# A change to a kernel

A Trainium2 kernel in Tile. Each change is traced through the code before it is run; then its result is given, and at the end why.

## The inputs

From the reference program:

~~~python
kernel_name = 'mk_conv_seq_d4_conv_nchw128_f8d26d'
~~~

The reference program's inputs, by name, type and shape:

~~~text
x: float32 [2, 128, 64, 64]
L0_conv_gn_w: float32 [128]
L0_conv_gn_b: float32 [128]
L0_conv_w_qkv: float32 [384, 128]
L0_conv_b_qkv: float32 [384]
L0_conv_w_proj: float32 [128, 128]
L0_conv_b_proj: float32 [128]
L1_conv_cv1_w: float32 [64, 128, 3, 3]
L1_conv_cv1_g: float32 [64]
L1_conv_cv1_b: float32 [64]
L1_conv_conv0_w: float32 [128, 64, 9, 9]
L1_conv_conv0_g: float32 [128]
L1_conv_conv0_b: float32 [128]
L1_conv_offx_w: float32 [18, 64, 3, 3]
L1_conv_offx_b: float32 [18]
L1_conv_offx_g: float32 [18]
L1_conv_offx_beta: float32 [18]
L1_conv_dscx_w: float32 [128, 64, 9]
L1_conv_dscx_b: float32 [128]
L1_conv_gnx_g: float32 [128]
L1_conv_gnx_b: float32 [128]
L1_conv_offy_w: float32 [18, 64, 3, 3]
L1_conv_offy_b: float32 [18]
L1_conv_offy_g: float32 [18]
L1_conv_offy_beta: float32 [18]
L1_conv_dscy_w: float32 [128, 64, 9]
L1_conv_dscy_b: float32 [128]
L1_conv_gny_g: float32 [128]
L1_conv_gny_b: float32 [128]
L1_conv_fuse_w: float32 [128, 384, 1, 1]
L1_conv_fuse_g: float32 [128]
L1_conv_fuse_b: float32 [128]
L2_conv_w1: float32 [128, 128, 3, 3]
L2_conv_b1: float32 [128]
L2_conv_w2: float32 [128, 128, 3, 3]
L2_conv_b2: float32 [128]
L3_conv_ln_w: float32 [128]
L3_conv_ln_b: float32 [128]
L3_conv_W_in: float32 [512, 128]
L3_conv_conv_w: float32 [256, 1, 4]
L3_conv_conv_b: float32 [256]
L3_conv_W_xp: float32 [40, 256]
L3_conv_W_dt: float32 [256, 8]
L3_conv_b_dt: float32 [256]
L3_conv_A_log: float32 [256, 16]
L3_conv_Dp: float32 [256]
L3_conv_W_out: float32 [128, 256]
L3_conv_W_fuse: float32 [128, 512]
L3_conv_b_fuse: float32 [128]
~~~

## The kernel

This version passes the check below. Parts that the changes do not touch are left out, as marked.

~~~python
from contextlib import ExitStack
import numpy as np
import concourse.bass as bass
import concourse.tile as tile
from concourse import mybir
from concourse.masks import make_identity
from concourse._compat import with_exitstack
F32 = mybir.dt.float32
F16 = mybir.dt.float16
BF16 = mybir.dt.bfloat16
F32R = mybir.dt.float32r
I32 = mybir.dt.int32
AF = mybir.ActivationFunctionType
ALU = mybir.AluOpType
AX = mybir.AxisListType
PSUM = bass.MemoryType.PSUM
P = 128
NB = 2
HW = 64
L = HW * HW
BLK = 512
NBLK = L // BLK
RB = BLK // HW
NH = 4
CH = P // NH
K9 = 9
KC = K9 // 2
HP = HW + 2
H8 = HW + 2 * KC
N_STATE = 16
DTR = 8
VEC = [
# ... lines 33 to 39 left out
VI = {n: i for i, n in enumerate(VEC)}
class Ctx:
    pass
def interior(g, b, r0=0, rows=HW):
    return g.xa[:, b, 1 + r0 : 1 + r0 + rows, 1 : 1 + HW]
def columns(g, b, w0, n):
    return g.xa[:, b, 1 : 1 + HW, 1 + w0 : 1 + w0 + n].rearrange("p h w -> p w h")
def img(t):
    return t.rearrange("p (r w) -> p r w", w=HW)
def vec(g, name):
    i = VI[name]
    return g.vecs[:, i : i + 1]
def group_affine(g, sm, ps_tile, mv, grp, gamma, beta, eps, unbias):
    nc = g.nc
    nc.tensor.matmul(ps_tile[:, 0:1], grp, mv[:, 0:1], start=True, stop=True)
    mg = sm.tile([P, 1], F32, name="ga_mg")
    nc.vector.tensor_copy(mg, ps_tile[:, 0:1])
    dm = sm.tile([P, 1], F32, name="ga_dm")
    nc.vector.tensor_sub(dm, mv[:, 0:1], mg)
    vt = sm.tile([P, 1], F32, name="ga_vt")
    nc.vector.scalar_tensor_tensor(vt, dm, dm, mv[:, 1:2], ALU.mult, ALU.add)
    nc.tensor.matmul(ps_tile[:, 1:2], grp, vt, start=True, stop=True)
    sd = sm.tile([P, 1], F32, name="ga_sd")
    nc.scalar.activation(sd, ps_tile[:, 1:2], AF.Sqrt, bias=eps, scale=unbias)
    rs = sm.tile([P, 1], F32, name="ga_rs")
    nc.vector.reciprocal(rs, sd)
    sc = sm.tile([P, 1], F32, name="ga_sc")
    nc.vector.tensor_mul(sc, rs, gamma)
    tm = sm.tile([P, 1], F32, name="ga_tm")
    nc.vector.tensor_mul(tm, mg, sc)
    sh = sm.tile([P, 1], F32, name="ga_sh")
    nc.vector.tensor_sub(sh, beta, tm)
    return sc, sh
def flat(ap):
    return ap.rearrange("p r w -> p (r w)")
def layer0(g, I):
    nc, tc = g.nc, g.tc
    with ExitStack() as ctx:
        w = ctx.enter_context(tc.tile_pool(name="l0w", bufs=1))
        dr = ctx.enter_context(tc.tile_pool(name="l0dr", bufs=1, space=bass.MemoryType.DRAM))
        wv = w.tile([P, P], F32, name="wv")
        nc.scalar.dma_start(wv, I["wvT"])
        bv = w.tile([P, P], F32, name="bv")
        nc.scalar.dma_start(bv, I["bv"].partition_broadcast(P))
        wp3 = w.tile([96, NH, P], F32, name="wp3")
        nc.scalar.dma_start(wp3, I["wproj3"])
        flag = w.tile([1, 1], I32, name="flag")
        qd = [dr.tile([P, L], F32, name=f"qd{b}") for b in range(NB)]
        kd = [dr.tile([P, L], F32, name=f"kd{b}") for b in range(NB)]
        with ExitStack() as pctx:
            pw = pctx.enter_context(tc.tile_pool(name="l0pw", bufs=1))
            sm = pctx.enter_context(tc.tile_pool(name="l0psm", bufs=2))
            cp = pctx.enter_context(tc.tile_pool(name="l0cp", bufs=3))
            psq = pctx.enter_context(tc.tile_pool(name="l0psq", bufs=3, space=PSUM))
            psg = pctx.enter_context(tc.tile_pool(name="l0psg", bufs=2, space=PSUM))
            wqk = pw.tile([P, 4, P], F32, name="wqk")
            nc.scalar.dma_start(wqk, I["wqkT"])
            grp = pw.tile([P, P], F32, name="grp")
            nc.scalar.dma_start(grp, I["grp_mod"])
            hsel = pw.tile([P, NH], F32, name="hsel")
            nc.scalar.dma_start(hsel, I["hsel"])
            top = pw.tile([P, NB, 2, NBLK], F32, name="top")
            for b in range(NB):
                st = sm.tile([P, NBLK, 6], F32, name="st")
                for k in range(NBLK):
                    nc.vector.bn_stats(st[:, k, :], interior(g, b, k * RB, RB).rearrange("p r w -> p r w"))
                mv = sm.tile([P, 2], F32, name="mv")
                nc.vector.bn_aggr(mv, st.rearrange("p k s -> p (k s)"))
                pg = psg.tile([P, BLK], F32, name="pm")
# ... lines 109 to 113 left out
                for k in range(NBLK):
                    cols = slice(k * BLK, (k + 1) * BLK)
                    xv = interior(g, b, k * RB, RB)
                    cs = cp.tile([P, 2, BLK], F32, name="cs")
                    nc.sync.dma_start(cs, I["cossin"][:, :, cols])
                    for j, (n1, dst) in enumerate((("bq", qd[b]), ("bk", kd[b]))):
                        pq = psq.tile([P, 2, BLK], F32, name="pq")
                        for i in range(2):
                            nc.tensor.matmul(pq[:, i, :], wqk[:, 2 * j + i, :], xv, start=True, stop=True)
                        t1 = sm.tile([P, BLK], F32, name="rt1")
                        nc.vector.scalar_tensor_tensor(t1, pq[:, 0, :], vec(g, n1), cs[:, 0, :], ALU.add, ALU.mult)
                        t2 = sm.tile([P, BLK], F32, name="rt2")
                        nc.vector.scalar_tensor_tensor(t2, pq[:, 1, :], vec(g, n1 + "s"), cs[:, 1, :], ALU.add, ALU.mult)
                        t3 = cp.tile([P, BLK], F32, name="rt3")
# ... lines 128 to 130 left out
            t4 = pw.tile([P, NB, 2], F32, name="t4")
            nc.vector.tensor_reduce(t4, top, AX.X, ALU.max)
            nc.vector.tensor_mul(t4, t4, t4)
            pn = psg.tile([P, BLK], F32, name="pm")
# ... lines 135 to 138 left out
            hn = pw.tile([1, NB, 2, NH], F32, name="hn")
            nc.vector.tensor_copy(hn.rearrange("p b j h -> p (b j h)"), pn[0:1, : NB * 2 * NH])
            pr = pw.tile([1, NB, NH], F32, name="pr")
            nc.vector.tensor_mul(pr, hn[:, :, 0, :], hn[:, :, 1, :])
            ok = pw.tile([1, NB, NH], F32, name="ok")
            nc.vector.tensor_scalar(ok, pr, 81.0, None, ALU.is_lt)
            okm = pw.tile([1, 1], F32, name="okm")
# ... lines 146 to 152 left out
def project_v(g, b, wv, bv, v3, sm, ps_tile):
    nc = g.nc
    nc.gpsimd.memset(v3[:, :, :, 3 * CH :], 1.0)
    for k in range(NBLK):
        xf = sm.tile([P, BLK], F32, name="xf")
# ... lines 158 to 163 left out
        v32 = sm.tile([P, 4, NH, CH], F32, name="v32")
# ... lines 165 to 171 left out
        nc.vector.tensor_copy(dst[:, :, :, 0:CH], v32)
        nc.gpsimd.tensor_sub(v32, v32, dst[:, :, :, 0:CH])
        nc.vector.tensor_copy(dst[:, :, :, CH : 2 * CH], v32)
        nc.gpsimd.tensor_sub(dst[:, :, :, 2 * CH : 3 * CH], v32, dst[:, :, :, CH : 2 * CH])
def attend(g, wv, bv, wp3, qd, kd):
    nc, tc = g.nc, g.tc
    NS = L // P
    GR = 2
    with ExitStack() as ctx:
        kp = ctx.enter_context(tc.tile_pool(name="l0kp", bufs=2))
        qp = ctx.enter_context(tc.tile_pool(name="l0qp", bufs=2))
        vp = ctx.enter_context(tc.tile_pool(name="l0vp", bufs=2))
        sm = ctx.enter_context(tc.tile_pool(name="l0asm", bufs=2))
        ep = ctx.enter_context(tc.tile_pool(name="l0ep", bufs=8))
        pss = ctx.enter_context(tc.tile_pool(name="l0pss", bufs=3, space=PSUM))
        psa = ctx.enter_context(tc.tile_pool(name="l0psa", bufs=2, space=PSUM))
        k4, v3, q4 = {}, {}, {}
        def load_k(b):
            k4[b] = kp.tile([P, NH, NS // 4, P], F32, name="k4")
            for h in range(NH):
                src = kd[b][h * CH : (h + 1) * CH, :].rearrange("p (j r m) -> p j r m", r=4, m=P)
                for r in range(4):
                    nc.sync.dma_start(k4[b][r * CH : (r + 1) * CH, h], src[:, :, r, :])
        def load_q(b, h):
            q4[b, h] = qp.tile([P, L], F32, name="q4")
            for r in range(4):
                nc.sync.dma_start(q4[b, h][r * CH : (r + 1) * CH, :], qd[b][h * CH : (h + 1) * CH, :])
        def load_v(b):
            v3[b] = vp.tile([P, NS, NH, P], BF16, name="v3")
            project_v(g, b, wv, bv, v3[b], sm, lambda: pss.tile([P, GR, BLK], F32, name="ps")[:, 0, :])
        def scores(group):
            ps = pss.tile([P, GR, BLK], F32, name="ps")
            for i, (b, h, qb, kb) in enumerate(group):
                rows = slice((kb % 4) * CH, (kb % 4 + 1) * CH)
                nc.tensor.matmul(
                    ps[:, i, :], k4[b][rows, h, kb // 4, :], q4[b, h][rows, qb * BLK : (qb + 1) * BLK],
                    start=True, stop=True,
                )
            e = ep.tile([P, GR, BLK], F16, name="e16")
            n = len(group)
            nc.scalar.activation(e[:, :n, :], ps[:, :n, :], AF.Exp)
            return e
        acc = None
        def weigh(group, e):
            nonlocal acc
            for i, (b, h, qb, kb) in enumerate(group):
                if kb == 0:
                    acc = psa.tile([P, BLK], F32, name="acc")
                nc.tensor.matmul(acc, v3[b][:, kb, h, :], e[:, i, :], start=(kb == 0), stop=(kb == NS - 1))
                if kb == NS - 1:
                    done.append((b, h, qb, normalise(acc)))
        def normalise(acc):
            rec = sm.tile([96, BLK], F32, name="rec")
            nc.vector.reciprocal(rec[0:32], acc[96:128])
            nc.vector.tensor_copy(rec[32:64], rec[0:32])
            nc.vector.tensor_copy(rec[64:96], rec[0:32])
            an = sm.tile([96, BLK], F32, name="an")
            nc.vector.tensor_tensor(an, acc[0:96], rec, ALU.mult)
            return an
        def project(b, h, qb, an):
            pp = pss.tile([P, GR, BLK], F32, name="ps")
            nc.tensor.matmul(pp[:, 0, :], wp3[:, h, :], an, start=True, stop=True)
            xv = interior(g, b, qb * RB, RB)
            if h == 0:
                nc.vector.scalar_tensor_tensor(xv, img(pp[:, 0, :]), vec(g, "b_proj"), xv, ALU.add, ALU.add)
            else:
                nc.vector.tensor_add(xv, xv, img(pp[:, 0, :]))
        units = [
            (b, h, qb, kb) for b in range(NB) for h in range(NH) for qb in range(NBLK) for kb in range(NS)
        ]
        load_k(0)
# ... lines 243 to 245 left out
        held, done = [], []
# ... lines 247 to 267 left out
def attend_any(g, wv, bv, wp3, qd, kd):
    nc, tc = g.nc, g.tc
    NS = L // P
    with ExitStack() as ctx:
        big = ctx.enter_context(tc.tile_pool(name="l0big", bufs=1))
        sm = ctx.enter_context(tc.tile_pool(name="l0sm", bufs=2))
        at = ctx.enter_context(tc.tile_pool(name="l0at", bufs=2))
        pss = ctx.enter_context(tc.tile_pool(name="l0ps2", bufs=2, space=PSUM))
        pst = ctx.enter_context(tc.tile_pool(name="l0pst", bufs=2, space=PSUM))
        pso = ctx.enter_context(tc.tile_pool(name="l0pso", bufs=1, space=PSUM))
        id16 = big.tile([P, P], F16, name="id16")
        nc.vector.tensor_copy(id16, g.ident)
        for b in range(NB):
            qr = big.tile([P, L], F32, name="qr")
            kr = big.tile([P, L], F32, name="kr")
            nc.sync.dma_start(qr, qd[b])
            nc.sync.dma_start(kr, kd[b])
            v3 = big.tile([P, NS, NH, P], BF16, name="v3s")
            project_v(g, b, wv, bv, v3, sm, lambda: pss.tile([P, 2, BLK], F32, name="ps")[:, 0, :])
            def scores(qt, h):
                rows = slice(h * CH, (h + 1) * CH)
                s16 = at.tile([P, L], F16, name="s16")
                mx = sm.tile([P, 4], F32, name="mx")
                for j in range(4):
                    ps = pss.tile([P, 2, BLK], F32, name="ps")
                    for i in range(2):
                        k0 = (2 * j + i) * BLK
                        nc.tensor.matmul(
                            ps[:, i, :],
                            qr[rows, qt * P : (qt + 1) * P],
                            kr[rows, k0 : k0 + BLK],
                            start=True,
                            stop=True,
                        )
                    nc.vector.tensor_scalar(
                        s16[:, j * 2 * BLK : (j + 1) * 2 * BLK],
                        ps.rearrange("p a b -> p (a b)"),
                        1.0, None, ALU.mult, ALU.max, accum_out=mx[:, j : j + 1],
                    )
                nm16 = sm.tile([P, 1], F16, name="nm16")
                with nc.allow_low_precision("the reference's softmax is in float16"):
                    nc.vector.tensor_reduce(nm16, mx, AX.X, ALU.max, negate=True)
                nm = sm.tile([P, 1], F32, name="nm")
                nc.vector.tensor_scalar(nm, nm16, 8.0, None, ALU.add)
                e16 = at.tile([P, L], F16, name="e16s")
                return s16, nm, e16
            for qt in range(NS):
                aT = sm.tile([96, NH, P], F32, name="aT")
                for h in range(NH):
                    s16, nm, e16 = scores(qt, h)
                    nc.scalar.activation(e16, s16, AF.Exp, bias=nm)
                    pt = at.tile([P, NS, P], F16, name="pt")
                    for j in range(4):
                        pp = pst.tile([P, 8, P], F16, name="pp")
# ... lines 322 to 325 left out
                    po = pso.tile([P, P], F32, name="po")
                    for s in range(NS):
                        nc.tensor.matmul(po, v3[:, s, h, :], pt[:, s, :], start=(s == 0), stop=(s == NS - 1))
                    rec = sm.tile([96, P], F32, name="recs")
                    for j in range(3):
                        nc.vector.reciprocal(rec[32 * j : 32 * j + 32], po[96:128])
                    nc.vector.tensor_tensor(aT[:, h, :], po[0:96], rec, ALU.mult)
                pp = pso.tile([P, P], F32, name="pm")
                for h in range(NH):
                    nc.tensor.matmul(pp, wp3[:, h, :], aT[:, h, :], start=(h == 0), stop=(h == NH - 1))
                xv = interior(g, b, qt * 2, 2)
                nc.vector.scalar_tensor_tensor(xv, img(pp), vec(g, "b_proj"), xv, ALU.add, ALU.add)
def layer1(g, I):
    nc, tc = g.nc, g.tc
    with ExitStack() as ctx:
        big = ctx.enter_context(tc.tile_pool(name="l1big", bufs=1))
        sm = ctx.enter_context(tc.tile_pool(name="l1sm", bufs=2))
        hr = big.tile([P, H8, H8], F32, name="hr")
        fu = big.tile([P, NB, L], F32, name="fu")
        cum = big.tile([50, L], F32, name="cum")
        dsw = big.tile([P, 2, K9, P], F32, name="dsw")
        for b in range(NB):
            nc.scalar.dma_start(dsw[64 * b : 64 * b + 64], I["dscT"])
        grp = big.tile([P, P], F32, name="grp1")
        nc.scalar.dma_start(grp, I["grp_div"])
        fw = big.tile([P, 3, P], F32, name="fw")
        nc.scalar.dma_start(fw, I["fuseT"])
        with ExitStack() as actx:
            a = actx.enter_context(tc.tile_pool(name="l1a", bufs=1))
            ps = actx.enter_context(tc.tile_pool(name="l1ps", bufs=2, space=PSUM))
            cw = a.tile([P, 9, 64], F32, name="cw")
            nc.sync.dma_start(cw, I["cv1T"])
            w0 = a.tile([P, 81, P], F32, name="w0")
# ... lines 359 to 361 left out
            ow = a.tile([P, 9, 50], F32, name="ow")
            nc.scalar.dma_start(ow, I["offT"])
            ov = a.tile([50, 3], F32, name="ov")
            nc.scalar.dma_start(ov, I["offv"])
            cmat = a.tile([50, 50], F32, name="cmat")
            nc.scalar.dma_start(cmat, I["cum"])
            ob = a.tile([50, 1], F32, name="ob")
            nc.vector.scalar_tensor_tensor(ob, ov[:, 0:1], ov[:, 1:2], ov[:, 2:3], ALU.mult, ALU.add)
            hz = a.tile([P, H8, H8], F32, name="hz")
            nc.gpsimd.memset(hz, 0.0)
            for k in range(NBLK):
                r0 = k * RB
                pc = ps.tile([P, BLK], F32, name="pc")
                for b in range(NB):
                    for t in range(9):
                        dy, dx = divmod(t, 3)
                        nc.tensor.matmul(
                            pc[64 * b : 64 * b + 64, :],
                            cw[:, t, :],
                            g.xa[:, b, r0 + dy : r0 + dy + RB, dx : dx + HW],
                            start=(t == 0),
                            stop=(t == 8),
                        )
                nc.scalar.activation(
                    hz[:, KC + r0 : KC + r0 + RB, KC : KC + HW], img(pc), AF.Gelu,
                    bias=vec(g, "cv1_b"), scale=vec(g, "cv1_g"),
                )
            lo, hi = KC, KC + HW
            nc.gpsimd.tensor_copy(hr[:, lo:hi, lo:hi], hz[:, lo:hi, lo:hi])
            nc.gpsimd.tensor_copy(hr[:, 0:lo, lo:hi], hz[:, lo : lo + 1, lo:hi].to_broadcast([P, KC, HW]))
            nc.gpsimd.tensor_copy(hr[:, hi:, lo:hi], hz[:, hi - 1 : hi, lo:hi].to_broadcast([P, KC, HW]))
            nc.gpsimd.tensor_copy(hr[:, :, 0:lo], hr[:, :, lo : lo + 1].to_broadcast([P, H8, KC]))
            nc.gpsimd.tensor_copy(hr[:, :, hi:], hr[:, :, hi - 1 : hi].to_broadcast([P, H8, KC]))
            for k in range(NBLK):
                r0 = k * RB
                pc = ps.tile([P, BLK], F32, name="pc")
                for t in range(9):
                    dy, dx = divmod(t, 3)
                    y0, x0 = r0 + KC - 1 + dy, KC - 1 + dx
                    nc.tensor.matmul(
                        pc[:50, :], ow[:, t, :], hz[:, y0 : y0 + RB, x0 : x0 + HW],
                        start=(t == 0), stop=(t == 8),
                    )
                th = sm.tile([50, BLK], F32, name="th")
                nc.scalar.activation(th, pc[:50, :], AF.Tanh, bias=ob, scale=ov[:, 0:1])
                pu = ps.tile([P, BLK], F32, name="pc")
                nc.tensor.matmul(pu[:50, :], cmat, th, start=True, stop=True)
                nc.vector.tensor_copy(cum[:, k * BLK : (k + 1) * BLK], pu[:50, :])
            for k in range(NBLK):
                r0 = k * RB
                acc = [ps.tile([P, BLK], F32, name=f"acc{b}") for b in range(NB)]
                for t in range(81):
                    dy, dx = divmod(t, 9)
                    for b in range(NB):
                        rows = slice(64 * b, 64 * b + 64)
                        nc.tensor.matmul(
                            acc[b], w0[rows, t, :], hz[rows, r0 + dy : r0 + dy + RB, dx : dx + HW],
                            start=(t == 0), stop=(t == 80),
                        )
                for b in range(NB):
                    o = sm.tile([P, BLK], F32, name="osil")
                    nc.scalar.activation(o, acc[b], AF.Silu, bias=vec(g, "conv0_b"), scale=vec(g, "conv0_g"))
                    pf = ps.tile([P, BLK], F32, name="pf")
                    nc.tensor.matmul(pf, fw[:, 0, :], o, start=True, stop=True)
                    nc.vector.tensor_copy(fu[:, b, k * BLK : (k + 1) * BLK], pf)
        with ExitStack() as bctx:
            bp = bctx.enter_context(tc.tile_pool(name="l1b", bufs=1))
            wk = bctx.enter_context(tc.tile_pool(name="l1wk", bufs=4))
            ps = bctx.enter_context(tc.tile_pool(name="l1ps2", bufs=2, space=PSUM))
            sel = bp.tile([50, K9, NB, 64], F32, name="sel")
# ... lines 432 to 438 left out
            dvec = bp.tile([P, K9], F32, name="dvec")
# ... lines 440 to 442 left out
            for di, nm in enumerate(("x", "y")):
                rows = slice(32 * di, 32 * di + 2 * K9)
                oraw = bp.tile([P, NB, L], F32, name="oraw")
                st = sm.tile([P, NB, NBLK, 6], F32, name="st1")
                for k in range(NBLK):
                    r0 = k * RB
                    cols = slice(k * BLK, (k + 1) * BLK)
                    hats = {}
                    for d in sorted(range(-KC, KC + 1), key=lambda d: -abs(d)):
                        hat = bp.tile([50, BLK], F32, name=f"hat{d + KC}")
                        nc.scalar.activation(hat[rows], cum[rows, cols], AF.Abs, bias=dvec[rows, d + KC : d + KC + 1])
                        nc.scalar.activation(hat[rows], hat[rows], AF.Relu, bias=g.one[rows], scale=-1.0)
                        hats[d] = hat
                    acc = [ps.tile([P, BLK], F32, name=f"acd{b}") for b in range(NB)]
                    order = sorted(range(K9), key=lambda t: -abs(t - KC))
                    for t in order:
                        kk = t - KC
                        feat = None
                        for d in range(-abs(kk), abs(kk) + 1):
                            dy, dx = (d, kk) if di == 0 else (kk, d)
                            hv = hr[:, r0 + KC + dy : r0 + KC + dy + RB, KC + dx : KC + dx + HW]
                            if kk == 0:
                                feat = hv
                                break
                            bc = ps.tile([P, BLK], F32, name="bc")
                            nc.tensor.matmul(
                                bc, sel[rows, t].rearrange("p b c -> p (b c)"), hats[d][rows],
                                start=True, stop=True,
                            )
                            if feat is None:
                                feat = wk.tile([P, RB, HW], F32, name="feat")
                                nc.vector.tensor_tensor(feat, img(bc), hv, ALU.mult)
                            else:
                                pd = wk.tile([P, RB, HW], F32, name="pd")
                                nc.vector.tensor_tensor(pd, img(bc), hv, ALU.mult)
                                eng = nc.vector if n_add % 3 == 2 else nc.gpsimd
                                n_add += 1
                                eng.tensor_add(feat, feat, pd)
# ... lines 481 to 486 left out
                    for b in range(NB):
                        nc.scalar.activation(oraw[:, b, cols], acc[b], AF.Identity, bias=vec(g, f"dsc{nm}_b"))
                        nc.vector.bn_stats(st[:, b, k, :], oraw[:, b, cols])
                for b in range(NB):
                    mv = sm.tile([P, 2], F32, name="mv1")
                    nc.vector.bn_aggr(mv, st[:, b].rearrange("p k s -> p (k s)"))
                    pg = ps.tile([P, BLK], F32, name="pf")
                    sc, sh = group_affine(g, sm, pg, mv, grp, vec(g, f"gn{nm}_g"), vec(g, f"gn{nm}_b"), g.eps5, 1.0)
                    for k in range(NBLK):
                        cols = slice(k * BLK, (k + 1) * BLK)
                        o = sm.tile([P, BLK], F32, name="osil2")
                        nc.scalar.activation(o, oraw[:, b, cols], AF.Silu, bias=sh, scale=sc)
                        pf = ps.tile([P, BLK], F32, name="pf")
                        nc.tensor.matmul(pf, fw[:, 1 + di, :], o, start=True, stop=True)
                        nc.vector.tensor_add(fu[:, b, cols], fu[:, b, cols], pf)
            for b in range(NB):
                for k in range(2):
                    cols = slice(k * L // 2, (k + 1) * L // 2)
                    nc.scalar.activation(fu[:, b, cols], fu[:, b, cols], AF.Silu, bias=vec(g, "fuse_b"), scale=vec(g, "fuse_g"))
            for b in range(NB):
                st = sm.tile([P, NBLK, 6], F32, name="st2")
                for k in range(NBLK):
                    nc.vector.bn_stats(st[:, k, :], fu[:, b, k * BLK : (k + 1) * BLK])
                mv = sm.tile([P, 2], F32, name="mv2")
                nc.vector.bn_aggr(mv, st.rearrange("p k s -> p (k s)"))
                nmean = sm.tile([P, 1], F32, name="nmean")
                nc.vector.tensor_scalar(nmean, mv[:, 0:1], -1.0, None, ALU.mult)
                den = sm.tile([P, 1], F32, name="den")
                nc.vector.tensor_scalar(den, mv[:, 1:2], 4.0 * L / (L - 1.0), 4.0e-4, ALU.mult, ALU.add)
                inv = sm.tile([P, 1], F32, name="inv")
                nc.vector.reciprocal(inv, den)
                for k in range(NBLK // 2):
                    cols = slice(k * 2 * BLK, (k + 1) * 2 * BLK)
                    e = sm.tile([P, 2 * BLK], F32, name="gate")
                    nc.scalar.activation(e, fu[:, b, cols], AF.Square, bias=nmean)
                    nc.scalar.activation(e, e, AF.Sigmoid, bias=g.half, scale=inv)
                    nc.vector.tensor_mul(e, e, fu[:, b, cols])
                    xv = interior(g, b, k * 2 * RB, 2 * RB)
                    nc.gpsimd.tensor_add(xv, xv, img(e))
def layer2(g, I):
    nc, tc = g.nc, g.tc
    with ExitStack() as ctx:
        a = ctx.enter_context(tc.tile_pool(name="l2a", bufs=1))
        ps = ctx.enter_context(tc.tile_pool(name="l2ps", bufs=4, space=PSUM))
        ws = []
        for n in (1, 2):
            wt = a.tile([P, 9, P], F32, name=f"w{n}")
            nc.sync.dma_start(wt, I[f"w{n}T"])
            ws.append(wt)
        b23 = a.tile([P, 1], F32, name="b23")
        nc.vector.tensor_scalar(b23, vec(g, "b2"), 1.0 / 3.0, None, ALU.mult)
        ta = a.tile([P, NB, HP, HP], F32, name="ta")
        nc.gpsimd.memset(ta, 0.0)
        for step in range(3):
            for j, (src, wt) in enumerate(((g.xa, ws[0]), (ta, ws[1]))):
                for b in range(NB):
                    for k in range(NBLK):
                        r0 = k * RB
                        pc = ps.tile([P, BLK], F32, name="pc2")
                        for t in range(9):
                            dy, dx = divmod(t, 3)
                            nc.tensor.matmul(
                                pc, wt[:, t, :], src[:, b, r0 + dy : r0 + dy + RB, dx : dx + HW],
                                start=(t == 0), stop=(t == 8),
                            )
                        if j == 0:
                            nc.scalar.activation(
                                ta[:, b, 1 + r0 : 1 + r0 + RB, 1 : 1 + HW], img(pc), AF.Relu, bias=vec(g, "b1")
                            )
                        else:
                            xv = interior(g, b, r0, RB)
                            nc.vector.scalar_tensor_tensor(xv, img(pc), 1.0 / 3.0, xv, ALU.mult, ALU.add)
                            nc.scalar.activation(xv, xv, AF.Relu if step == 2 else AF.Identity, bias=b23)
def layer3(g, I, out):
    nc, tc = g.nc, g.tc
    NJ = 4
    NNG = N_STATE // NJ
    HB = 3
    with ExitStack() as ctx:
        a = ctx.enter_context(tc.tile_pool(name="l3a", bufs=1))
        dr = ctx.enter_context(tc.tile_pool(name="l3dr", bufs=2, space=bass.MemoryType.DRAM))
        psd = ctx.enter_context(tc.tile_pool(name="l3psd", bufs=3, space=PSUM))
        psb = ctx.enter_context(tc.tile_pool(name="l3psb", bufs=2, space=PSUM))
        psy = ctx.enter_context(tc.tile_pool(name="l3psy", bufs=1, space=PSUM))
        psm = ctx.enter_context(tc.tile_pool(name="l3psm", bufs=2, space=PSUM))
        winz = a.tile([P, 2, P], F32, name="winz")
        nc.sync.dma_start(winz, I["winzT"])
        wxp = a.tile([P, 2, 40], F32, name="wxp")
        nc.sync.dma_start(wxp, I["wxpT"])
        wdt = a.tile([40, 2, P], F32, name="wdt")
        nc.sync.dma_start(wdt[32:40], I["wdtT"])
        am = a.tile([P, 2, 4, NNG], F32, name="am")
        nc.sync.dma_start(am, I["alog4"])
        nc.scalar.activation(am, am, AF.Exp)
        nc.vector.tensor_scalar(am, am, -1.0, None, ALU.mult)
        onesm = a.tile([P, P], F32, name="onesm")
        nc.vector.memset(onesm, 1.0 / P)
        mt = a.tile([P, 2, 4, P], F32, name="mt")
        wcs = a.tile([P, 2, 4, P], F32, name="wcs")
        with ExitStack() as sctx:
            st = sctx.enter_context(tc.tile_pool(name="l3st", bufs=1))
            wout = st.tile([P, 2, P], F32, name="wout")
            nc.sync.dma_start(wout, I["wout"])
            wfu = st.tile([P, 4, P], F32, name="wfu")
            nc.sync.dma_start(wfu, I["wfuseT"])
            for hf in range(2):
                pw = psb.tile([P, BLK], F32, name="pbc")
                nc.tensor.matmul(pw, wout[:, hf, :], wfu.rearrange("p d o -> p (d o)"), start=True, stop=True)
                nc.vector.tensor_copy(mt[:, hf].rearrange("p d o -> p (d o)"), pw)
            winx = st.tile([P, 2, P], F32, name="winx")
            nc.sync.dma_start(winx, I["winX"])
            for hf in range(2):
                pw = psb.tile([P, BLK], F32, name="pbc")
                for s in range(4):
                    ws = st.tile([P, P], F32, name="ws", bufs=2)
                    nc.vector.tensor_scalar(ws, winx[:, hf, :], vec(g, f"cw{hf}_{3 - s}"), None, ALU.mult)
                    nc.tensor.transpose(pw[:, s * P : (s + 1) * P], ws, g.ident)
                nc.vector.tensor_copy(wcs[:, hf].rearrange("p s o -> p (s o)"), pw)
        d4 = ctx.enter_context(tc.tile_pool(name="l3d4", bufs=2))
        wk = ctx.enter_context(tc.tile_pool(name="l3wk", bufs=4))
        up = ctx.enter_context(tc.tile_pool(name="l3u", bufs=2))
        ck = ctx.enter_context(tc.tile_pool(name="l3ck", bufs=2))
        sel = a.tile([4 * N_STATE, 2 * NNG, NJ, 32], F32R, name="sel")
        for p0 in (0, 32):
            nc.vector.tensor_copy(
                sel[p0 : p0 + 32].rearrange("p n j c -> p (n j) c"),
                g.ident[p0 : p0 + 32, p0 : p0 + 32].unsqueeze(2).to_broadcast([32, 32, 32]),
            )
        fold = a.tile([P, 32], F32, name="fold")
        for j in range(NJ):
            nc.vector.tensor_copy(fold[32 * j : 32 * j + 32], g.ident[32 * j : 32 * j + 32, 32 * j : 32 * j + 32])
        hl = a.tile([P, 2, NNG, 4, 1], F32, name="hl")
        xns = [a.tile([P, HW + 2 * HB, HW], F32, name=f"xn{b}") for b in range(NB)]
        N = {}
        def ln_mean(b, k):
            N["mean"] = psb.tile([P, BLK], F32, name="pbc")
            nc.tensor.matmul(N["mean"], onesm, interior(g, b, k * RB, RB), start=True, stop=True)
        def ln_square(b, k):
            xc = N["xc"] = ck.tile([P, BLK], F32, name="xc", bufs=1)
            nc.vector.tensor_sub(img(xc), interior(g, b, k * RB, RB), img(N["mean"]))
            N["sq"] = ck.tile([P, BLK], F32, name="sq", bufs=1)
            nc.scalar.activation(N["sq"], xc, AF.Square)
        def ln_var(b, k):
            N["var"] = psb.tile([P, BLK], F32, name="pbc")
            nc.tensor.matmul(N["var"], onesm, N["sq"], start=True, stop=True)
        def ln_scale(b, k):
            nc.scalar.activation(N["sq"], N["var"], AF.Ln, bias=g.eps5)
            nc.scalar.activation(N["sq"], N["sq"], AF.Exp, scale=-0.5)
            nc.gpsimd.tensor_mul(N["xc"], N["xc"], N["sq"])
        def ln_store(b, k):
            xn = xns[b]
            nc.scalar.activation(
                flat(xn[:, HB + k * RB : HB + (k + 1) * RB, :]), N["xc"], AF.Identity, bias=vec(g, "ln_b"), scale=vec(g, "ln_w")
            )
        def columns_halo(b):
            xn = xns[b]
            top, bot = xn[:, 0:HB, :], xn[:, HB + HW :, :]
            nc.gpsimd.tensor_copy(top[:, :, 1:], xn[:, HW : HW + HB, : HW - 1])
            nc.gpsimd.memset(top[:, :, 0:1], 0.0)
            nc.gpsimd.tensor_copy(bot[:, :, : HW - 1], xn[:, HB : 2 * HB, 1:])
            nc.gpsimd.memset(bot[:, :, HW - 1 :], 0.0)
        def rows_halo(b):
            nc.gpsimd.memset(xns[b][:, HB - 1, HW - HB :], 0.0)
            nc.gpsimd.memset(xns[b][:, HB + HW, :HB], 0.0)
        dirs = ((2, True, False), (3, True, True), (0, False, False), (1, False, True))
        blocks = [
            (b, nd, c)
            for b in range(NB)
            for nd in range(4)
            for c in (range(NBLK - 1, -1, -1) if dirs[nd][2] else range(NBLK))
        ]
        NBK = len(blocks)
        S = {}
        def window(blk, shift):
            b, nd, c = blk
            xn = xns[b]
            if dirs[nd][1]:
                r0 = HB - shift
                return xn[:, r0 : r0 + HW, c * RB : (c + 1) * RB].rearrange("p h w -> p w h")
            f0 = HB * HW + c * BLK - shift
            return flat(xn)[:, f0 : f0 + BLK]
        def shaped(blk, t):
            return img(t) if dirs[blk[1]][1] else t
        def conv(i, hf):
            blk = blocks[i]
            sgn = -1 if dirs[blk[1]][2] else 1
            pu = S[i]["pu", hf] = psm.tile([P, BLK], F32, name="pm3")
            for s in range(4):
                nc.tensor.matmul(shaped(blk, pu), wcs[:, hf, s, :], window(blk, sgn * s), start=(s == 0), stop=(s == 3))
        def conv_silu(i):
            u = S[i]["u"] = up.tile([P, 2, BLK], F32, name="u")
            for hf in range(2):
                nc.scalar.activation(u[:, hf, :], S[i].pop(("pu", hf)), AF.Silu, bias=vec(g, f"cb_{hf}"))
            nc.scalar.preload_act_table_set("natural_log_exp_and_others")
        def zproj(i):
            S[i]["pz"] = []
            for hf in range(2):
                pz = psm.tile([P, BLK], F32, name="pm3")
                nc.tensor.matmul(shaped(blocks[i], pz), winz[:, hf, :], window(blocks[i], 0), start=True, stop=True)
                S[i]["pz"].append(pz)
        def zproj_silu(i):
            z = S[i]["z"] = up.tile([P, 2, BLK], F32, name="z", bufs=1)
            for hf, pz in enumerate(S[i].pop("pz")):
                nc.scalar.activation(z[:, hf, :], pz, AF.Silu)
            nc.scalar.preload_act_table_set("natural_log_exp_and_others")
        def xproj(i):
            S[i]["px"] = px = psm.tile([P, BLK], F32, name="pm3")
            for hf in range(2):
                nc.tensor.matmul(px[:40, :], wxp[:, hf, :], S[i]["u"][:, hf, :], start=(hf == 0), stop=(hf == 1))
        def xproj_copy(i):
            px = S[i].pop("px")
            S[i]["xd"] = ck.tile([40, BLK], F32, name="xd", bufs=1)
            nc.scalar.copy(S[i]["xd"][32:40], px[32:40, :])
            bc = S[i]["bc"] = ck.tile([4 * N_STATE, BLK], F32R, name="bc")
            nc.scalar.copy(bc[0:32], px[0:32, :])
            nc.vector.tensor_sub(bc[32:64], px[0:32, :], bc[0:32].bitcast(F32))
        def delta(i):
            S[i]["pdt"] = []
            for hf in range(2):
                pdt = psm.tile([P, BLK], F32, name="pm3")
                nc.tensor.matmul(pdt, wdt[32:40, hf, :], S[i]["xd"][32:40], start=True, stop=True)
                S[i]["pdt"].append(pdt)
        def softplus(i, hf):
            pdt = S[i]["pdt"][hf]
            dd = ck.tile([P, 2, BLK], F32, name="dd")
            e = ck.tile([P, BLK], F32, name="e")
            nc.scalar.activation(e, pdt, AF.Abs, bias=vec(g, f"bdt_{hf}"))
            nc.scalar.activation(dd[:, 0, :], pdt, AF.Relu, bias=vec(g, f"bdt_{hf}"))
            nc.scalar.activation(e, e, AF.Exp, scale=-1.0)
            nc.scalar.activation(e, e, AF.Ln, bias=g.one)
            S[i]["dd", hf] = dd, e
        def spread(i, hf):
            s_ = S[i]
            dd, e = s_.pop(("dd", hf))
            nc.gpsimd.tensor_add(dd[:, 0, :], dd[:, 0, :], e)
            nc.gpsimd.tensor_mul(dd[:, 1, :], dd[:, 0, :], s_["u"][:, hf, :])
            dx = dr.tile([P, 2, BLK], F32, name="dx")
            nc.sync.dma_start(dx, dd)
            dd4 = d4.tile([P, 2, 4, BLK], F32, name="dd4")
# ... lines 726 to 730 left out
        def weights(k):
            i, hf, ng = groups[k]
            s_ = S[i]
            pb = psb.tile([P, BLK], F32, name="pbc")
            nc.tensor.matmul(pb, sel[:, ng].rearrange("p j c -> p (j c)"), s_["bc"], start=True, stop=True)
            if hf == 0:
                pc = psb.tile([P, BLK], F32, name="pbc")
                nc.tensor.matmul(pc, sel[:, NNG + ng].rearrange("p j c -> p (j c)"), s_["bc"], start=True, stop=True)
                s_["pb", ng], s_["pc", ng] = pb, pc
            G[k] = {"pb": pb, "db": wk.tile([P, 4, BLK], F32, name="db")}
        def copies(k, n):
            i, hf, ng = groups[k]
            if hf == 0:
                t = ck.tile([P, BLK], F32, name=f"{n}4_{ng}", bufs=1)
                nc.scalar.copy(t, S[i].pop(("p" + n, ng)))
                S[i][n, ng] = t
        def db_dve(k):
            i, hf, ng = groups[k]
            x, n = G[k], 3
            nc.vector.tensor_tensor(
                x["db"][:, :n, :], x["pb"].unsqueeze(1).to_broadcast([P, n, BLK]), S[i]["d4", hf][:, 1, :n, :], ALU.mult
            )
        def db_pool(k):
            i, hf, ng = groups[k]
            x, n = G[k], 3
            nc.gpsimd.tensor_tensor(
                x["db"][:, n:, :], S[i]["b", ng].unsqueeze(1).to_broadcast([P, 4 - n, BLK]), S[i]["d4", hf][:, 1, n:, :], ALU.mult
            )
        def expo(k, q):
            i, hf, ng = groups[k]
            da = psd.tile([P, BLK], F32, name="da")
            nc.scalar.activation(da, S[i]["d4", hf][:, 0, q, :], AF.Exp, scale=am[:, hf, q, ng : ng + 1])
            G[k]["da", q] = da
        def scan(k, q):
            i, hf, ng = groups[k]
            d0, d1 = G[k].pop(("da", q)), G[k]["db"][:, q, :]
            if dirs[blocks[i][1]][2]:
                d0, d1 = d0[:, ::-1], d1[:, ::-1]
            first = i % NBLK == 0
            nc.vector.tensor_tensor_scan(d1, d0, d1, 0.0 if first else hl[:, hf, ng, q, :], ALU.mult, ALU.add)
        def keep(k):
            i, hf, ng = groups[k]
            last = 0 if dirs[blocks[i][1]][2] else BLK - 1
            nc.scalar.copy(hl[:, hf, ng], G[k]["db"][:, :, last : last + 1])
        def cmul(k):
            i, hf, ng = groups[k]
            for h in range(2):
                v = G[k]["db"][:, 2 * h : 2 * h + 2, :]
                nc.gpsimd.tensor_mul(v, v, S[i]["c", ng].unsqueeze(1).to_broadcast([P, 2, BLK]))
        def sums(k):
            i, hf, ng = groups[k]
            if ng == 0:
                S[i]["y", hf] = psy.tile([P, BLK], F32, name="py")
            for q in range(4):
                nc.tensor.matmul(
                    S[i]["y", hf][32 * q : 32 * q + 32, :], fold, G[k]["db"][:, q, :],
                    start=(ng == 0), stop=(ng == NNG - 1),
                )
            del G[k]
        def gate(i, hf):
            s_ = S[i]
            gt = s_["gt", hf] = ck.tile([P, BLK], F32, name="gt")
            nc.vector.scalar_tensor_tensor(
                gt, s_["u"][:, hf, :], vec(g, f"dp_{hf}"), s_.pop(("y", hf)), ALU.mult, ALU.add
            )
        def gate_z(i, hf):
            gt = S[i]["gt", hf]
            nc.gpsimd.tensor_mul(gt, gt, S[i]["z"][:, hf, :])
        def finish(i):
            b, nd, c = blocks[i]
            s_ = S.pop(i)
            pf = psm.tile([P, BLK], F32, name="pm3")
            for hf in range(2):
                nc.tensor.matmul(pf, mt[:, hf, dirs[nd][0], :], s_["gt", hf], start=(hf == 0), stop=(hf == 1))
            xv = columns(g, b, c * RB, RB) if dirs[nd][1] else interior(g, b, c * RB, RB)
            if nd == 0:
                nc.vector.scalar_tensor_tensor(xv, img(pf), vec(g, "b_fuse"), xv, ALU.add, ALU.add)
            elif nd < 3:
                nc.vector.tensor_add(xv, xv, img(pf))
            else:
                res = ck.tile([P, BLK], F32, name="res", bufs=1)
                nc.vector.tensor_add(img(res), xv, img(pf))
                nc.sync.dma_start(out[b, :, c * BLK : (c + 1) * BLK], res)
        groups = [(i, hf, ng) for i in range(NBK) for hf in range(2) for ng in range(NNG)]
        G = {}
        def begin(i):
            if i < NBK:
                S[i] = {}
                if i % (4 * NBLK) == 0:
                    columns_halo(blocks[i][0])
                if i % (4 * NBLK) == 2 * NBLK:
                    rows_halo(blocks[i][0])
                conv(i, 0)
        def front(i, slot):
            if i < NBK:
                if slot == 0:
                    conv(i, 1)
                elif slot == 1:
                    conv_silu(i)
                    xproj(i)
                elif slot == 2:
                    xproj_copy(i)
                    delta(i)
                elif slot == 3:
                    softplus(i, 0)
                elif slot == 4:
                    spread(i, 0)
                    softplus(i, 1)
                elif slot == 5:
                    spread(i, 1)
            if 0 < i <= NBK and slot == 5:
                zproj(i - 1)
            if 0 < i <= NBK and slot == 6:
                zproj_silu(i - 1)
            if slot == 7:
                begin(i + 1)
        LN = {4: ln_mean, 5: ln_square, 6: ln_var, 7: ln_scale, 8: ln_store}
        def next_norm(i, slot):
            for j, s in ((i, slot), (i - 1, slot + 8)):
                b, k = divmod(j, 4 * NBLK)
                k -= 4 * NBLK - 2 - NBLK
                if j >= 0 and b + 1 < NB and 0 <= k < NBLK and s in LN:
                    LN[s](b + 1, k)
        with tc.manual_schedule():
            nc.scalar.preload_act_table_set("natural_log_exp_and_others")
            for k in range(NBLK):
                for s in LN.values():
                    s(0, k)
            begin(0)
            for slot in range(8):
                front(0, slot)
            weights(0)
            copies(0, "b")
            copies(0, "c")
            db_dve(0)
            db_pool(0)
            units = [(k, q) for k in range(len(groups)) for q in range(4)]
            AHEAD = 2
            for u in range(AHEAD):
                expo(*units[u])
            for k in range(len(groups) + 8):
                i, slot = divmod(k, 8)
                live = k < len(groups)
# ... lines 874 to 906 left out
def body(ctx, tc, I, out, layers=(0, 1, 2, 3), dump=None):
# ... lines 908 to 910 left out
    keep = ctx.enter_context(tc.tile_pool(name="keep", bufs=1))
    g.xa = keep.tile([P, NB, HP, HP], F32, name="xa")
    for b in range(NB):
        nc.sync.dma_start(interior(g, b), I["x"][b].rearrange("c (h w) -> c h w", w=HW))
    for e in (0, HP - 1):
        nc.gpsimd.memset(g.xa[:, :, e, :], 0.0)
        nc.gpsimd.memset(g.xa[:, :, 1 : HP - 1, e], 0.0)
    g.vecs = keep.tile([P, len(VEC)], F32, name="vecs")
    nc.scalar.dma_start(g.vecs, I["vecs"])
    g.ident = keep.tile([P, P], F32, name="ident")
    make_identity(nc, g.ident)
    cst = keep.tile([P, 4], F32, name="cst")
    for i, v in enumerate((1e-6, 1e-5, 1.0, 0.5)):
        nc.vector.memset(cst[:, i : i + 1], v)
    g.eps6, g.eps5, g.one, g.half = (cst[:, i : i + 1] for i in range(4))
    if 0 in layers:
        layer0(g, I)
# ... lines 928 to 933 left out
    else:
        for b in range(NB):
            nc.sync.dma_start(out[b].rearrange("c (h w) -> c h w", w=HW), interior(g, b))
def _constants():
    dh = P // 2
    inv_freq = 1.0 / 10000.0 ** (np.arange(0, dh, 2, dtype=np.float32) / dh)
    f = np.arange(HW, dtype=np.float32)[:, None] * inv_freq[None, :]
    fh = np.broadcast_to(f[:, None, :], (HW, HW, P // 4))
    fw = np.broadcast_to(f[None, :, :], (HW, HW, P // 4))
    freqs = np.concatenate([fh, fw], axis=-1).reshape(L, dh)
    scale = 1.0 / np.sqrt(np.sqrt(CH))
    sign = np.tile(np.array([-1.0, 1.0], np.float32), P // 2)[:, None]
    cossin = scale * np.stack(
        [np.repeat(np.cos(freqs), 2, axis=1).T, sign * np.repeat(np.sin(freqs), 2, axis=1).T], axis=1
    )
# ... lines 949 to 960 left out
def _arrays(i):
# ... lines 962 to 969 left out
    cols = {
        "gn_w": l0["gn_w"], "gn_b": l0["gn_b"], "bq": bq, "bqs": swap(bq), "bk": bk, "bks": swap(bk),
        "b_proj": l0["b_proj"], "cv1_g": two(l1["cv1_g"]), "cv1_b": two(l1["cv1_b"]),
        "b1": l2["b1"], "b2": l2["b2"], "ln_w": l3["ln_w"], "ln_b": l3["ln_b"], "b_fuse": l3["b_fuse"],
    }
    for n in ("conv0_g", "conv0_b", "dscx_b", "gnx_g", "gnx_b", "dscy_b", "gny_g", "gny_b", "fuse_g", "fuse_b"):
# ... lines 976 to 1011 left out
def kernel(**inputs):
# ... lines 1013 to 1016 left out
    for name, a in _arrays(inputs).items():
        arrays[f"in_{name}"] = a
        aps[name] = nc.dram_tensor(f"in_{name}", a.shape, mybir.dt.from_np(a.dtype), kind="ExternalInput").ap()
    out = nc.dram_tensor("out_0", (NB, P, L), F32, kind="ExternalOutput").ap()
# ... lines 1021 to 1025 left out
~~~

## The check

Each version is built for the chip and then run in the instruction-level simulator with its race detector on. The run must end, and the outputs must be finite and agree with the reference within bounds. A version can fail by a data race, a semaphore race, a deadlock, NaN or inf, wrong values, a read of memory that it has not written, or a refusal by the build. The simulator fills memory that was never written with NaN and refuses most reads of bytes that still belong to an earlier tile. Tile gives a tile its slot at its first write; tiles of one tag take their slots in the order in which the code first writes them, while other ready work may be reordered; a deadlock over slots is found when the kernel is built. The race detector takes semaphore waits and drains, with what follows from them, as order. Queue order serves between TensorE's matmuls and transposes, except in the row-tile case below; on another engine it does not order a compute instruction's write after an earlier compute instruction's read, whatever the distance. It also counts as data races, when nothing orders them, two engines on one PSUM bank and 32-partition quadrant, reads included; two matmuls from different row tiles of one tiling mode into one bank and quadrant; and two Pool instructions in which different Q7 cores both read or both write the same 16 partitions, the cores being counted from each operand's start partition. A wait on an engine's compute instruction covers its earlier compute instructions. Most reads of SBUF or PSUM bytes last written under another tensor's name are refused, padding included.

## Change 1, to the kernel above

~~~diff
--- before.py
+++ after.py
@@ -577,8 +577,6 @@
         nc.sync.dma_start(wdt[32:40], I["wdtT"])
         am = a.tile([P, 2, 4, NNG], F32, name="am")
         nc.sync.dma_start(am, I["alog4"])
-        nc.scalar.activation(am, am, AF.Exp)
-        nc.vector.tensor_scalar(am, am, -1.0, None, ALU.mult)
         onesm = a.tile([P, P], F32, name="onesm")
         nc.vector.memset(onesm, 1.0 / P)
         mt = a.tile([P, 2, 4, P], F32, name="mt")
@@ -619,24 +617,24 @@
         xns = [a.tile([P, HW + 2 * HB, HW], F32, name=f"xn{b}") for b in range(NB)]
         N = {}
         def ln_mean(b, k):
-            N["mean"] = psb.tile([P, BLK], F32, name="pbc")
-            nc.tensor.matmul(N["mean"], onesm, interior(g, b, k * RB, RB), start=True, stop=True)
+            N[k, "mean"] = psb.tile([P, BLK], F32, name="pbc")
+            nc.tensor.matmul(N[k, "mean"], onesm, interior(g, b, k * RB, RB), start=True, stop=True)
         def ln_square(b, k):
-            xc = N["xc"] = ck.tile([P, BLK], F32, name="xc", bufs=1)
-            nc.vector.tensor_sub(img(xc), interior(g, b, k * RB, RB), img(N["mean"]))
-            N["sq"] = ck.tile([P, BLK], F32, name="sq", bufs=1)
-            nc.scalar.activation(N["sq"], xc, AF.Square)
+            xc = N[k, "xc"] = ck.tile([P, BLK], F32, name="e")
+            nc.vector.tensor_sub(img(xc), interior(g, b, k * RB, RB), img(N[k, "mean"]))
+            N[k, "sq"] = ck.tile([P, BLK], F32, name="sq")
+            nc.scalar.activation(N[k, "sq"], xc, AF.Square)
         def ln_var(b, k):
-            N["var"] = psb.tile([P, BLK], F32, name="pbc")
-            nc.tensor.matmul(N["var"], onesm, N["sq"], start=True, stop=True)
+            N[k, "var"] = psb.tile([P, BLK], F32, name="pbc")
+            nc.tensor.matmul(N[k, "var"], onesm, N[k, "sq"], start=True, stop=True)
         def ln_scale(b, k):
-            nc.scalar.activation(N["sq"], N["var"], AF.Ln, bias=g.eps5)
-            nc.scalar.activation(N["sq"], N["sq"], AF.Exp, scale=-0.5)
-            nc.gpsimd.tensor_mul(N["xc"], N["xc"], N["sq"])
+            nc.scalar.activation(N[k, "sq"], N[k, "var"], AF.Ln, bias=g.eps5)
+            nc.scalar.activation(N[k, "sq"], N[k, "sq"], AF.Exp, scale=-0.5)
+            nc.gpsimd.tensor_mul(N[k, "xc"], N[k, "xc"], N[k, "sq"])
         def ln_store(b, k):
             xn = xns[b]
             nc.scalar.activation(
-                flat(xn[:, HB + k * RB : HB + (k + 1) * RB, :]), N["xc"], AF.Identity, bias=vec(g, "ln_b"), scale=vec(g, "ln_w")
+                flat(xn[:, HB + k * RB : HB + (k + 1) * RB, :]), N[k, "xc"], AF.Identity, bias=vec(g, "ln_b"), scale=vec(g, "ln_w")
             )
         def columns_halo(b):
             xn = xns[b]
@@ -853,9 +851,12 @@
                     LN[s](b + 1, k)
         with tc.manual_schedule():
             nc.scalar.preload_act_table_set("natural_log_exp_and_others")
-            for k in range(NBLK):
-                for s in LN.values():
-                    s(0, k)
+            nc.scalar.activation(am, am, AF.Exp)
+            nc.vector.tensor_scalar(am, am, -1.0, None, ALU.mult)
+            for t in range(NBLK + 4):
+                for s in (8, 7, 6, 5, 4):
+                    if 0 <= t + 4 - s < NBLK:
+                        LN[s](0, t + 4 - s)
             begin(0)
             for slot in range(8):
                 front(0, slot)
~~~

### Trace

1. The diff in order.
 - `am`'s Exp and its multiply by -1.0 leave the setup after the `alog4` load. Buffer `am` [P, 2, 4, 4], ScalarE then VectorE.
 - The keys of `N` change from `"mean"` to `(k, "mean")`, and likewise for `xc`, `sq` and `var`. Python only.
 - `xc` moves from tag `xc` with `bufs=1` to tag `e` of pool `ck`, which takes the pool's `bufs=2` and is shared with `softplus`.
 - `sq` loses `bufs=1` and so has 2 slots.
 - The `am` pair reappears inside `tc.manual_schedule()`, after the table preload.
 - The prologue over the NBLK = 8 blocks, once one block at a time, becomes a skewed loop of 12 trips that runs stages 8, 7, 6, 5, 4 in that order.

2. Do any readers of `am` come before its new place? The printed reader is `expo`: `nc.scalar.activation(da, ..., AF.Exp, scale=am[:, hf, q, ng : ng + 1])`. It is first called by `expo(*units[u])`, after `front` and `weights`. The moved lines come before the LN loop, so they precede every `expo`. Load to Exp to multiply to `expo` is a chain of accesses to one tile, for which Tile makes the waits. The operands are float32 SBUF on ScalarE and VectorE, as before. This closes.

3. Keys next. For block k, `ln_mean` writes `N[k, "mean"]`, `ln_square` reads it and sets `xc` and `sq`, `ln_var` sets `var`, `ln_scale` reads `var`, `sq` and `xc`, and `ln_store` reads `xc`. The loop calls `LN[s](0, t + 4 - s)`, so stage s of block k runs at trip t = k + s - 4: mean at k, square at k+1, var at k+2, scale at k+3, store at k+4. Every key is set on an earlier trip than the one that reads it. At t = 11 only s = 8 has an index in range (k = 7), so the last block is stored. For b = 1, `next_norm` sets each key again with the same k before reading it. No stale handle is used.

4. Does the skew overrun the two PSUM slots of `pbc`? First writes in code order are: m0 (t=0), m1 (t=1), v0 and m2 (t=2), v1 and m3 (t=3), v2 and m4 (t=4).
 - v0 takes m0's slot; m0's last reader is the square of block 0 at t=1, which is earlier.
 - m2 takes m1's slot; the square of block 1 is at t=2, s=5, ahead of s=4.
 - v1 takes v0's slot; v0's reader, the Ln of block 0, is at t=3, s=7, ahead of s=6.
 - m3 takes m2's slot; the square of block 2 at t=3, s=5 comes first.
 The pattern repeats through a middle trip: at t=6, scale 3 reads v3, then v4 takes its slot, square 5 reads m5, then m6 takes that slot. At the tail, t=9 runs scale 6 ahead of v7, and no mean is left. In code order, every reuse has its release earlier, so PSUM does not block.

5. Now `sq`, with 2 slots. It is written at t = k+1, rewritten at k+3 by Ln and Exp, and last read there by `nc.gpsimd.tensor_mul(N[k, "xc"], N[k, "xc"], N[k, "sq"])`. sq2 is first written at t=3, s=5, and needs sq0's slot. The last read of sq0 is at t=3, s=7, which is issued earlier. Tag `sq` closes with exactly two buffers.

6. Now `xc` on tag `e`. The pool is `tc.tile_pool(name="l3ck", bufs=2)` and the call is `ck.tile([P, BLK], F32, name="e")` with no override, so there are 2 slots. That the name is the tag is seen from `name=f"{n}4_{ng}", bufs=1`: these tiles stay live together in `S` for several groups, one slot each. The lifetime of `xc` runs from the subtraction in `ln_square` (t = k+1) to `ln_store` (t = k+4), one trip longer than that of `sq`.
 - t=1: square 0 writes xc0, slot 0.
 - t=2: square 1 writes xc1, slot 1.
 - t=3: s=8 gives k = -1 and is skipped; s=7 scales block 0; s=6 is var 1; s=5 is square 2, whose `nc.vector.tensor_sub(img(xc), ...)` first-writes xc2. It needs slot 0.
 - t=4: s=8 runs `ln_store(0, 0)`, the last reader of xc0.
 The release of slot 0 therefore stands one trip after the write that needs it.

7. Can the store overtake? `ln_store(0, 0)` is a ScalarE activation. In code order, ahead of it on ScalarE stands the t=3 activation `nc.scalar.activation(N[k, "sq"], xc, AF.Square)` for k=2, which reads xc2. That activation needs the VectorE subtraction into xc2, which needs the release of xc0, which needs the ScalarE store behind it. The Trainium skill's PSUM page states that ScalarE and VectorE queues are strict FIFO, so the chip cannot let the store pass. The cycle is: sub 2 waits for store 0, store 0 stands behind Square 2, Square 2 waits for sub 2.

8. Could the builder instead move the store ahead of Square 2? Its data dependencies would allow that, since it needs only scale 0. The region is under `tc.manual_schedule()`, whose name and use, with stage slots and table preloads placed by hand, indicate that the written order is kept. Its definition is not printed, so this is the one remaining doubt. In the old prologue each block finished its store before the next square, so one `xc` slot sufficed in written order.

9. Sharing of tag `e` later. `softplus` writes `e` at slot 3 and slot 4, and `spread` consumes them at slots 4 and 5. The xc of `next_norm` is written at slot 5 and stored at slot 0 of the next i. xc takes the slot of the first `e`, released by `spread(i, 0)` at slot 4; the next `softplus(i, 0)` at slot 3 follows the earlier `e` and leaves xc's slot alone. The steady state has no comparable demand for three live tiles, though the order of calls within a slot lies in the omitted lines. In the prologue, `front` starts only after all stores.

10. Space and races. `xc`'s 2 KiB slot disappears and `sq` gains 2 KiB, so the pool's total is unchanged. The new orders are between Tile tiles, which carry dependency waits. Nothing here outranks step 7.

11. Forecast: a circular wait over the two slots of tag `e`, first met at square 2 (t=3) and expected to be found while building, since slots are granted then. It is certain if written order is kept, and avoided only if the scheduler hoists `ln_store` past the Square of block 2.

Verdict before the run: it deadlocks (chance of passing: 8 in 100).

### Result

The version deadlocked.

~~~text
DeadlockException: Deadlock detected!
Tile e_43641 (needed by I-43642, InstTensorTensor from kernel.py::624) is waiting for a slot of tag 'e' (without tag= or offset=, a tile's tag is its name) of pool 'l3ck' (bufs=2); all of that tag's slots are held by e_43622, e_43630.
Tile pbc_43645 (needed by I-43646, InstMatmult from kernel.py::621) is waiting for a slot of tag 'pbc' (without tag= or offset=, a tile's tag is its name) of pool 'l3psb' (bufs=2); all of that tag's slots are held by pbc_43634, pbc_43639.
If the tiles on a line above must be live at the same time, raise bufs= for their tag or give some of them another tag.
  line 1022, in kernel: with tile.TileContext(nc) as tc:
~~~

## Trying a fix

Step 6 found this fault: tile e_43641 is the third `xc`, whose `tensor_sub` at line 624 finds tag 'e' of 'l3ck' held by e_43622 and e_43630, blocks 0 and 1. Tile pbc_43645, a mean at line 621, follows. A repair must place `ln_store` of block 0 before square 2 without needing another buffer.

~~~diff
--- before.py
+++ after.py
@@ -854,8 +854,9 @@
             nc.scalar.activation(am, am, AF.Exp)
             nc.vector.tensor_scalar(am, am, -1.0, None, ALU.mult)
-            for t in range(NBLK + 4):
-                for s in (8, 7, 6, 5, 4):
-                    if 0 <= t + 4 - s < NBLK:
-                        LN[s](0, t + 4 - s)
+            for t in range(NBLK + 3):
+                for s in (7, 8, 6, 5, 4):
+                    k = t + 4 - min(s, 7)
+                    if 0 <= k < NBLK:
+                        LN[s](0, k)
             begin(0)
             for slot in range(8):
~~~

Each trip now scales and stores block t - 3 before squaring block t - 1, so tag 'e' never needs more than two live `xc` tiles. The last trip, t = 10, stores block 7. The `pbc` and `sq` orders stay as traced, and no memory is added. The store only waits for its own block's Pool multiply. The remaining risk is the second batch's norm sharing 'e' with `softplus` in the partly omitted loop, where slots 3 to 5 look compatible. Chance of passing: 88 in 100.

The patched version passed the check.

The pass confirms that storing block t - 3 in the trip of its scale breaks the cycle; the patched version was not run on a chip. "must place `ln_store` of block 0 before square 2" is too strong: a third slot for `xc` would also do, space permitting. The patch cures the fault and keeps the skew, but gives up the trip between Pool's multiply and the store. "look compatible" rested partly on left-out lines.

## Why change 1 failed

A slot of a tag is granted at the new tile's first write, once the old tile's last reader is done; by the check's rule, tiles of one tag are first written in code order. With two slots, block k's last reader must therefore be able to run before block k+2's first write. Here it could not, because `ln_store(0, 0)` stood behind the `Square` of block 2 on ScalarE, and that `Square` reads the tile whose first write was waiting. Before the change, each block's store ended the block before the next square, so even `bufs=1` sufficed for `xc`.

On a chip. The build stops while the instructions are being ordered, so no program exists and nothing reaches a chip.

The trace in hindsight. The trace's forecast was right. Step 6 decided it by setting the xc2 write at t=3 against the store of xc0 at t=4, and step 7 closed the cycle through `Square`. Step 4's "PSUM does not block" speaks of code order; the message's `pbc` wait is a consequence of the stalled subtraction, as block 2's mean cannot be released. Step 8 rested on the name `tc.manual_schedule()`, whose definition is not printed; the result settles that `ln_store(0, 0)` was not moved ahead. Step 9 rested partly on left-out lines for the order within a slot; the patched version keeps that sharing of tag `e` and passes.

To carry over. When a one-block-at-a-time loop under `tc.manual_schedule()` is skewed, count for each tag the trips from first write to last reader, given `bufs`. A reuse of a slot that is written after the old tile's last reader makes no such cycle. Where the last reader is written later, check that neither its engine's order nor its inputs put it behind work that waits for the new tile.
